# A change to a kernel

A Trainium2 kernel in Tile for eight cores. Each change is traced through the code before it is run; then its result is given, and at the end why.

## The inputs

From the reference program:

~~~python
kernel_name = 'mk_recurrent_d2_jaxref_r8_aeaab0'
~~~

The reference program's inputs, by name, type and shape, before any split over the cores:

~~~text
L0_attn_hidden_states: bfloat16 [2, 512, 256]
L0_attn_Wq: bfloat16 [256, 256]
L0_attn_Wk: bfloat16 [256, 64]
L0_attn_Wv: bfloat16 [256, 64]
L0_attn_Wo: bfloat16 [256, 256]
L0_ffn_w_gate_up: bfloat16 [2048, 256]
L0_ffn_w_down: bfloat16 [256, 1024]
L1_attn_W_in: bfloat16 [768, 256]
L1_attn_b_in: bfloat16 [768]
L1_attn_W_out: bfloat16 [256, 256]
L1_attn_b_out: bfloat16 [256]
L1_ffn_router_w: bfloat16 [256, 8]
L1_ffn_gate_w: bfloat16 [8, 256, 512]
L1_ffn_up_w: bfloat16 [8, 256, 512]
L1_ffn_down_w: bfloat16 [8, 512, 256]
~~~

## The kernel

This version passes the check below.

~~~python
import numpy as np
import ml_dtypes
from concourse import mybir
import concourse.bass as bass
BF = mybir.dt.bfloat16
F32 = mybir.dt.float32
F16 = mybir.dt.float16
U32 = mybir.dt.uint32
ALU = mybir.AluOpType
AX = mybir.AxisListType
ACTF = mybir.ActivationFunctionType
ENG = mybir.EngineType
THETA = 10000.0
def input_shard_spec():
    return {"L0_attn_hidden_states": ("core_a", None, None)}
def _tables():
    f0 = 1.0 / THETA ** (np.arange(0, 8, 2, dtype=np.float32) / 8.0)
    pos = np.arange(512, dtype=np.float32)
    ang = pos[:, None] * np.repeat(f0, 2)[None, :]
    sg8 = np.where(np.arange(8) % 2 == 0, -1.0, 1.0)[None, :]
    cs0 = np.concatenate([np.cos(ang), np.ones((512, 8)), np.sin(ang) * sg8], axis=1).astype(np.float32)
    f1 = 1.0 / THETA ** (np.arange(0, 128, 2, dtype=np.float32) / 128.0)
    a1 = pos[:, None] * np.repeat(f1, 2)[None, :]
    c1, s1 = np.cos(a1), np.sin(a1) * np.where(np.arange(128) % 2 == 0, -1.0, 1.0)[None, :]
    own = np.zeros((8, 128, 4 * 128 + 8), np.float32)
    for r in range(8):
        t = slice((r % 4) * 128, (r % 4) * 128 + 128)
        own[r, :, 0:128] = c1[t].T
        own[r, :, 128:256] = s1[t].T
        own[r, :, 256:384] = c1[t]
        own[r, :, 384:512] = s1[t]
        own[r, :, 512 + (r // 4) * 4: 516 + (r // 4) * 4] = 1.0
    cst = np.zeros((128, 128 + 8), np.float32)
    cst[:, 0:128] = np.eye(128)
    cst[:, 128:136] = np.arange(8)[None, :]
    bf = ml_dtypes.bfloat16
    return cs0, own.reshape(8 * 128, 520).astype(bf), cst.astype(bf)
def kernel(tc, ins, outs):
    nc = tc.nc
    V, A, G, T, S = nc.vector, nc.scalar, nc.gpsimd, nc.tensor, nc.sync
    cs0_np, own_np, cst_np = _tables()
    cs0_d = nc.inline_tensor(cs0_np, name="cs0_tab")
    own_d = nc.inline_tensor(own_np, name="own_tab")
    cst_d = nc.inline_tensor(cst_np, name="cst_tab")
    x = ins["L0_attn_hidden_states"][:, :, :].rearrange("b s d -> (b s) d")
    out = outs[0]
    with tc.sbuf_pool(name="c", bufs=1) as cp, tc.sbuf_pool(name="w", bufs=2) as wp, \
            tc.psum_pool(name="ps", bufs=1) as pp, \
            tc.manual_schedule(engines={ENG.PE, ENG.Activation, ENG.DVE, ENG.Pool, ENG.SP}):
        bank = {"S": 4, "T": 3, "mo": 1}
        def ps(tag, shape, dt=F32):
            return pp.tile(shape, dt, name=tag, tag=tag, bufs=bank[tag])
        pidp = T.partition_id()
        dum = cp.tile([128, 8], F32, name="dum")
        V.memset(dum[:], 0.0)
        A.activation(dum[:, 0:4], dum[:, 4:8], ACTF.Exp)
        xb = cp.tile([128, 4, 256], BF, name="xb")
        S.dma_start(out=xb[:], in_=x.rearrange("(a p) d -> p a d", p=128))
        xT = cp.tile([128, 2, 512], BF, name="xT")
        S.dma_start_transpose(out=xT[:], in_=x)
        wkv = cp.tile([128, 2, 160], BF, name="wkv")
        wq = cp.tile([128, 2, 384], BF, name="wq")
        A.dma_start(out=wkv[:, :, 0:64], in_=ins["L0_attn_Wk"].rearrange("(k p) c -> p k c", p=128))
        A.dma_start(out=wkv[:, :, 96:160], in_=ins["L0_attn_Wv"].rearrange("(k p) c -> p k c", p=128))
        A.dma_start(out=wq[:, :, 0:256], in_=ins["L0_attn_Wq"].rearrange("(k p) c -> p k c", p=128))
        cst = cp.tile([128, 136], BF, name="cst")
        S.dma_start(out=cst[:], in_=cst_d[:, :])
        rpk = cp.tile([128, 4, 24], F32, name="rpk")
        S.dma_start(out=rpk[:], in_=cs0_d[:, :].rearrange("(a p) c -> p a c", p=128))
        wguT = cp.tile([128, 2, 2048], BF, name="wguT")
        wgu = ins["L0_ffn_w_gate_up"]
        for c in range(2):
            for g in (0, 1024):
                S.dma_start_transpose(out=wguT[:, :, g + c * 512:g + c * 512 + 512], in_=wgu[g + c * 512:g + c * 512 + 512, :])
        wdT = cp.tile([128, 8, 256], BF, name="wdT")
        S.dma_start_transpose(out=wdT[:], in_=ins["L0_ffn_w_down"][:, :])
        winT = cp.tile([128, 2, 768], BF, name="winT")
        S.dma_start_transpose(out=winT[:], in_=ins["L1_attn_W_in"][:, :])
        woT = cp.tile([128, 2, 256], BF, name="woT")
        S.dma_start_transpose(out=woT[:], in_=ins["L1_attn_W_out"][:, :])
        wo = cp.tile([128, 2, 256], BF, name="wo")
        S.dma_start(out=wo[:], in_=ins["L0_attn_Wo"].rearrange("(k p) c -> p k c", p=128))
        bpad = cp.tile([1, 1024 + 128], BF, name="bpad")
        S.dma_start(out=bpad[0:1, 0:768], in_=ins["L1_attn_b_in"].rearrange("(o n) -> o n", o=1))
        S.dma_start(out=bpad[0:1, 768:1024], in_=ins["L1_attn_b_out"].rearrange("(o n) -> o n", o=1))
        rw = cp.tile([128, 2, 8], BF, name="rw")
        S.dma_start(out=rw[:], in_=ins["L1_ffn_router_w"].rearrange("(k p) e -> p k e", p=128))
        pids = S.partition_id()
        own = cp.tile([128, 520], BF, name="own")
        S.dma_start(out=own[:], in_=own_d[bass.ds(pids * 128, 128), :])
        gw = [cp.tile([128, 2, 512], BF, name=f"gw{e}") for e in range(8)]
        uw = [cp.tile([128, 2, 512], BF, name=f"uw{e}") for e in range(8)]
        dw = [cp.tile([128, 4, 256], BF, name=f"dw{e}") for e in range(8)]
        for e in range(8):
            S.dma_start(out=gw[e][:], in_=ins["L1_ffn_gate_w"][e].rearrange("(k p) i -> p k i", p=128))
            S.dma_start(out=uw[e][:], in_=ins["L1_ffn_up_w"][e].rearrange("(k p) i -> p k i", p=128))
            S.dma_start(out=dw[e][:], in_=ins["L1_ffn_down_w"][e].rearrange("(k p) i -> p k i", p=128))
        idb = cst[:, 0:128]
        meanw = cp.tile([128, 128], BF, name="meanw")
        V.memset(meanw[:], 1.0 / 256)
        zz = cp.tile([128, 512], BF, name="zz")
        V.memset(zz[:], 1.0)
        onesb = cp.tile([1, 128], BF, name="onesb")
        V.memset(onesb[:], 1.0)
        mhalf = cp.tile([128, 4], F32, name="mhalf")
        V.memset(mhalf[:], -0.5)
        kx = cp.tile([128, 16, 64], BF, name="kx")
        V.memset(kx[:], 0.0)
        V.memset(kx[:, :, 48:49], 1.0)
        negm = cp.tile([128, 8, 128], BF, name="negm")
        V.memset(negm[:], 0.0)
        qx = cp.tile([128, 2, 4, 2, 64], BF, name="qx")
        G.memset(qx[:], 0.0)
        ve = cp.tile([128, 4, 4, 33], BF, name="ve")
        G.memset(ve[:], 1.0)
        pidv = V.partition_id()
        own_v = pidv % 4
        def warm(n, tag):
            wt = ps(tag, [128, 512])
            for _ in range(n):
                T.matmul(wt[:], lhsT=meanw[:], rhs=zz[:], start=True, stop=True)
        warm(6, "S")
        for w, lo, n in ((wkv, 64, 4), (wq, 256, 16)):
            for o in range(2):
                G.tensor_copy(w[:, :, lo + o:lo + n * 8:2].rearrange("p k (h d) -> p k h d", d=4),
                              w[:, :, 0:n * 16].rearrange("p k (h d) -> p k h d", d=16)[:, :, :, 1 - o:8:2])
        ssq = cp.tile([128, 4], F32, name="ssq")
        for i in range(4):
            sqd = wp.tile([128, 256], BF, name=f"sqd{i % 2}")
            if i % 2:
                A.activation(sqd[:], xb[:, i, :], ACTF.Square, scale=1.0 / 16, accum_out=ssq[:, i:i + 1])
            else:
                V.scalar_tensor_tensor(out=sqd[:], in0=xb[:, i, :], scalar=1.0 / 256, in1=xb[:, i, :], op0=ALU.mult, op1=ALU.mult, accum_out=ssq[:, i:i + 1])
        xo = cp.tile([128, 256], BF, name="xo")
        V.tensor_copy(xo[:].unsqueeze(1), xb[:, bass.ds(own_v, 1), :])
        mps = ps("mo", [128, 4])
        for i in range(4):
            for k in range(2):
                T.matmul(mps[:, i:i + 1], lhsT=xT[:, k, i * 128:(i + 1) * 128], rhs=meanw[:, 0:1], start=k == 0, stop=k == 1)
        csk = ps("S", [128, 160])
        for k in range(2):
            T.matmul(csk[:], lhsT=meanw[:], rhs=wkv[:, k, :], start=k == 0, stop=k == 1)
        kvp = [ps("T", [128, 2, 160]) for _ in range(2)]
        for i in range(4):
            for k in range(2):
                T.matmul(kvp[i // 2][:, i % 2, :], lhsT=xT[:, k, i * 128:(i + 1) * 128], rhs=wkv[:, k, :], start=k == 0, stop=k == 1)
        csq = ps("S", [128, 384])
        for k in range(2):
            T.matmul(csq[:], lhsT=meanw[:], rhs=wq[:, k, :], start=k == 0, stop=k == 1)
        qps = ps("S", [128, 384])
        for k in range(2):
            T.matmul(qps[:], lhsT=xT[:, k, bass.ds((pidp % 4) * 128, 128)], rhs=wq[:, k, :], start=k == 0, stop=k == 1)
        warm(8, "S")
        cs = cp.tile([128, 160], F32, name="cs")
        A.activation(cs[:], csk[:], ACTF.Copy, scale=256.0)
        cq = cp.tile([128, 384], F32, name="cq")
        A.activation(cq[:], csq[:], ACTF.Copy, scale=256.0)
        sc = cp.tile([128, 4, 2], F32, name="sc")
        rs, nmr = sc[:, :, 0], sc[:, :, 1]
        nm = cp.tile([128, 4], F32, name="nm")
        V.tensor_scalar(out=nm[:], in0=mps[:], scalar1=-1.0, scalar2=None, op0=ALU.mult)
        m2 = cp.tile([128, 4], F32, name="m2")
        V.scalar_tensor_tensor(out=m2[:], in0=nm[:], scalar=-1.0, in1=nm[:], op0=ALU.mult, op1=ALU.mult)
        var = cp.tile([128, 4], F32, name="var")
        V.scalar_tensor_tensor(out=var[:], in0=ssq[:], scalar=1e-5, in1=m2[:], op0=ALU.add, op1=ALU.add)
        G.tensor_tensor(out=rs, in0=var[:], in1=mhalf[:], op=ALU.pow)
        nmo = cp.tile([128, 1], F32, name="nmo")
        V.tensor_copy(nmo[:], nm[:, bass.ds(own_v, 1)])
        kvu = cp.tile([128, 4, 96], F32, name="kvu")
        def fold(i):
            V.scalar_tensor_tensor(out=kvu[:, i, :], in0=cs[:, 0:96], scalar=nm[:, i:i + 1], in1=kvp[i // 2][:, i % 2, 0:96], op0=ALU.mult, op1=ALU.add)
        fold(0)
        fold(1)
        fold(2)
        V.tensor_tensor(out=nmr, in0=nm[:], in1=rs, op=ALU.mult)
        fold(3)
        own2 = cp.tile([128, 2], F32, name="own2")
        V.tensor_copy(own2[:].unsqueeze(1), sc[:, bass.ds(own_v, 1), :])
        rk = cp.tile([128, 4, 24], F32, name="rk")
        V.tensor_tensor(out=rk[:], in0=rpk[:], in1=rs.unsqueeze(2).broadcast_to([128, 4, 24]), op=ALU.mult)
        xn = cp.tile([128, 256], F32, name="xn")
        xh = cp.tile([128, 2, 256], BF, name="xh")
        G.tensor_scalar(out=xn[:], in0=xo[:], scalar1=own2[:, 0:1], scalar2=own2[:, 1:2], op0=ALU.mult, op1=ALU.add)
        A.activation(xh[:, 0, :], xo[:], ACTF.Identity, scale=own2[:, 0:1], bias=own2[:, 1:2])
        G.tensor_tensor(out=xh[:, 1, :], in0=xn[:], in1=xh[:, 0, :], op=ALU.subtract)
        xhT = cp.tile([128, 4, 128], BF, name="xhT")
        xhp = ps("mo", [128, 4, 128], BF)
        for u in range(2):
            for k in range(2):
                T.transpose(xhp[:, u * 2 + k, :], xh[:, u, k * 128:(k + 1) * 128], idb)
        vr = cp.tile([128, 4, 64], F32, name="vr")
        for i in range(4):
            A.activation(vr[:, i, :], kvp[i // 2][:, i % 2, 96:160], ACTF.Copy, scale=sc[:, i, 0:1])
        kn = cp.tile([128, 4, 4, 16], F32, name="kn")
        ks = cp.tile([128, 4, 4, 8], F32, name="ks")
        qn = cp.tile([128, 16, 16], F32, name="qn")
        qs = cp.tile([128, 16, 8], F32, name="qs")
        qu = cp.tile([128, 384], F32, name="qu")
        rq = cp.tile([128, 24], F32, name="rq")
        knf = kn[:].rearrange("p t v d -> p (t v) d")
        qxf = qx[:].rearrange("p a j u c -> p (a j) (u c)")
        qv = [qn[:, vp * 8:vp * 8 + 8, :].rearrange("p (u j) d -> p j u d", u=2) for vp in range(2)]
        V.tensor_tensor(out=kn[:], in0=kvu[:, :, 0:64].rearrange("p t (v d) -> p t v d", d=16), in1=rk[:, :, 0:16].unsqueeze(2).broadcast_to([128, 4, 4, 16]), op=ALU.mult)
        V.tensor_tensor(out=ks[:], in0=kvu[:, :, 64:96].rearrange("p t (v d) -> p t v d", d=8), in1=rk[:, :, 16:24].unsqueeze(2).broadcast_to([128, 4, 4, 8]), op=ALU.mult)
        V.tensor_scalar(out=rq[:].unsqueeze(1), in0=rk[:, bass.ds(own_v, 1), :], scalar1=0.25, scalar2=None, op0=ALU.mult)
        V.tensor_tensor(out=kn[:, :, :, 0:8], in0=kn[:, :, :, 0:8], in1=ks[:], op=ALU.add)
        V.scalar_tensor_tensor(out=qu[:], in0=cq[:], scalar=nmo[:], in1=qps[:], op0=ALU.mult, op1=ALU.add)
        A.copy(kx[:, :, 0:16], knf)
        A.copy(xhT[:], xhp[:])
        G.tensor_copy(kx[:, :, 16:32], kx[:, :, 0:16])
        V.tensor_tensor(out=qn[:], in0=qu[:, 0:256].rearrange("p (h d) -> p h d", d=16), in1=rq[:, 0:16].unsqueeze(1).broadcast_to([128, 16, 16]), op=ALU.mult)
        V.tensor_tensor(out=qs[:], in0=qu[:, 256:384].rearrange("p (h d) -> p h d", d=8), in1=rq[:, 16:24].unsqueeze(1).broadcast_to([128, 16, 8]), op=ALU.mult)
        V.tensor_tensor(out=kx[:, :, 32:48], in0=knf, in1=kx[:, :, 0:16], op=ALU.subtract)
        for vp in range(2):
            hs = slice(vp * 8, vp * 8 + 8)
            V.tensor_tensor(out=qn[:, hs, 0:8], in0=qn[:, hs, 0:8], in1=qs[:, hs, :], op=ALU.add)
        V.tensor_copy(qx[:, 0, :, :, 0:16], qv[0])
        A.copy(qx[:, 0, :, :, 32:48], qv[0])
        A.copy(qx[:, 1, :, :, 0:16], qv[1])
        A.copy(qx[:, 1, :, :, 32:48], qv[1])
        for vp in range(2):
            V.tensor_tensor(out=qx[:, vp, :, :, 16:32], in0=qv[vp], in1=qx[:, vp, :, :, 0:16], op=ALU.subtract)
        vn = cp.tile([128, 4, 64], F32, name="vn")
        G.tensor_tensor(out=vn[:], in0=cs[:, 96:160].unsqueeze(1).broadcast_to([128, 4, 64]), in1=nmr.unsqueeze(2).broadcast_to([128, 4, 64]), op=ALU.mult)
        G.tensor_tensor(out=vn[:], in0=vn[:], in1=vr[:], op=ALU.add)
        vv = vn[:].rearrange("p t (v d) -> p t v d", v=4)
        G.tensor_copy(ve[:, :, :, 0:16], vv)
        G.tensor_tensor(out=ve[:, :, :, 16:32], in0=vv, in1=ve[:, :, :, 0:16], op=ALU.subtract)
        h0 = cp.tile([128, 2, 8, 128], BF, name="h0")
        fg, fth = {}, {}
        def ffn(c, part=None):
            if part != 1:
                fg[c] = ps("T", [128, 4, 128])
            for s in range(4):
                if part is not None and s // 2 != part:
                    continue
                o = (s // 2) * 1024 + (c * 2 + s % 2) * 128
                for u in range(4):
                    T.matmul(fg[c][:, s, :], lhsT=wguT[:, u % 2, o:o + 128], rhs=xhT[:, u, :], start=u == 0, stop=u == 3)
        def ffn_act(c):
            th = wp.tile([128, 2, 128], F32, name="th", bufs=4)
            A.activation(th[:], fg[c][:, 0:2, :], ACTF.Tanh, scale=0.5)
            gs = wp.tile([128, 2, 128], F32, name="gs", bufs=4)
            A.copy(gs[:], fg[c][:, 0:2, :])
            fth[c] = th, gs
        def ffn_mul(c):
            th, gs = fth[c]
            V.scalar_tensor_tensor(out=th[:], in0=th[:], scalar=1.0, in1=fg[c][:, 2:4, :], op0=ALU.add, op1=ALU.mult)
            hf = wp.tile([128, 2, 128], F32, name="hf")
            G.tensor_tensor(out=hf[:], in0=th[:], in1=gs[:], op=ALU.mult)
            cc = slice(c * 2, c * 2 + 2)
            G.tensor_copy(h0[:, 0, cc, :], hf[:])
            G.tensor_tensor(out=h0[:, 1, cc, :], in0=hf[:], in1=h0[:, 0, cc, :], op=ALU.subtract)
        kT = cp.tile([128, 2, 512], BF, name="kT")
        kxf = kx[:].rearrange("p (t v) c -> p t (v c)", v=4)
        qT = cp.tile([128, 8, 128], BF, name="qT")
        q2 = cp.tile([128, 8, 128], BF, name="q2")
        atT = cp.tile([128, 2, 2, 128], BF, name="atT")
        rc = cp.tile([128, 16], F32, name="rc")
        af = cp.tile([128, 16, 16], F32, name="af")
        ah = cp.tile([128, 2, 2, 128], BF, name="ah")
        sS, opsT, pT = {}, {}, {}
        mo = [None]
        def strip(u):
            return slice(64 * u, 64 * u + 64)
        def kTr(vp, cp_):
            ktp = ps("S", [128, 512], BF)
            for t in range(4):
                T.transpose(ktp[:, t * 128:(t + 1) * 128], kxf[:, t, vp * 128:(vp + 1) * 128], idb)
            cp_(kT[:, vp, :], ktp[:])
        def qTr(vp):
            qtp = ps("S", [128, 4, 128], BF)
            for j in range(4):
                T.transpose(qtp[:, j, :], qxf[:, vp * 4 + j, :], idb)
            V.tensor_copy(qT[:, vp * 4:vp * 4 + 4, :], qtp[:])
        def Smm(w):
            if w > 7:
                return
            for u in range(2):
                sS[w, u] = ps("S", [128, 512])
                T.matmul(sS[w, u][:], lhsT=qT[strip(u), w, :], rhs=kT[strip(u), w // 4, :], start=True, stop=True, tile_position=(64 * u, 0))
        def mx(w, u):
            if w > 7:
                return
            V.tensor_reduce(out=negm[:, w, 64 * u + 48:64 * u + 49], in_=sS[w, u][:], axis=AX.X, op=ALU.max, negate=True)
        def aug(w):
            if w > 7:
                return
            if mo[0] is None:
                mo[0] = ps("mo", [128, 512])
            mp = mo[0][:, 384:512]
            T.matmul(mp, lhsT=idb, rhs=qT[:, w, :], start=True, stop=False)
            T.matmul(mp, lhsT=negm[:, w, :], rhs=idb, start=False, stop=True)
            A.copy(q2[:, w, :], mp)
        sT = {}
        def st(w):
            if w > 7:
                return
            sT[w] = [ps("T", [128, 4, 128]) for _ in range(2)]
            for t in range(4):
                for u in range(2):
                    T.matmul(sT[w][u][:, t, :], lhsT=kT[strip(u), w // 4, t * 128:(t + 1) * 128], rhs=q2[strip(u), w, :], start=True, stop=True, tile_position=(64 * u, 0))
        def ex(w, u):
            pT[w, u] = wp.tile([128, 4, 128], F16, name="pT", tag="pT", bufs=6)
            A.activation(pT[w, u][:], sT[w][u][:], ACTF.Exp)
        def pv(w):
            if w < 0:
                return
            vp, j = w // 4, w % 4
            if j == 0:
                opsT[vp] = mo[0][:, 0:264].rearrange("p (h c) -> p h c", c=33)
            for u in range(2):
                for t in range(4):
                    T.matmul(opsT[vp][:, u * 4 + j, :], lhsT=pT[w, u][:, t, :], rhs=ve[:, t, vp * 2 + u, :], start=t == 0, stop=t == 3)
        def norm(vp):
            o = opsT[vp]
            hs = slice(vp * 8, vp * 8 + 8)
            V.reciprocal(rc[:, hs], o[:, :, 32])
            V.tensor_reduce(out=af[:, hs, :], in_=o[:, :, 0:32].rearrange("p h (s d) -> p h d s", s=2), axis=AX.X, op=ALU.add)
            E = V if vp else G
            E.tensor_tensor(out=af[:, hs, :], in0=af[:, hs, :], in1=rc[:, hs].unsqueeze(2).broadcast_to([128, 8, 16]), op=ALU.mult)
            avf = af[:, hs, :].rearrange("p h d -> p (h d)")
            E.tensor_copy(ah[:, vp, 0, :], avf)
            E.tensor_tensor(out=ah[:, vp, 1, :], in0=avf, in1=ah[:, vp, 0, :], op=ALU.subtract)
        def normT(vp):
            tp = ps("S", [128, 2, 128], BF)
            for u in range(2):
                T.transpose(tp[:, u, :], ah[:, vp, u, :], idb)
            (V.tensor_copy if vp else A.copy)(atT[:, vp], tp[:])
        f0 = [None]
        def down(c):
            if c == 0:
                f0[0] = ps("S", [128, 256])
            for b in (c * 2, c * 2 + 1):
                for u in range(2):
                    T.matmul(f0[0][:], lhsT=h0[:, u, b, :], rhs=wdT[:, b, :], start=u + b == 0, stop=u == 1 and b == 7)
        ffn(0)
        kTr(0, A.copy)
        ffn_act(0)
        ffn(1)
        qTr(0)
        ffn(2, 0)
        Smm(0)
        ffn(2, 1)
        ffn_act(1)
        ffn_act(2)
        ffn_mul(0)
        mx(0, 0)
        Smm(1)
        ffn(3, 0)
        mx(0, 1)
        aug(0)
        ffn_mul(1)
        ffn_mul(2)
        ffn(3, 1)
        mx(1, 0)
        mx(1, 1)
        st(0)
        kTr(1, V.tensor_copy)
        qTr(1)
        Smm(2)
        ffn_act(3)
        ffn_mul(3)
        for w in range(8):
            mx(w + 2, 0)
            mx(w + 2, 1)
            ex(w, 0)
            pv(w - 1)
            aug(w + 1)
            Smm(w + 3)
            st(w + 1)
            ex(w, 1)
            if w == 4:
                norm(0)
            if w == 5:
                down(0)
            if w == 6:
                normT(0)
                down(1)
                down(2)
        down(3)
        pv(7)
        A.activation(dum[:, 0:4], dum[:, 4:8], ACTF.Silu)
        norm(1)
        s0 = ps("S", [128, 256])
        for u in range(2):
            T.matmul(s0[:], lhsT=atT[:, 0, u, :], rhs=wo[:, 0, :], start=u == 0, stop=False)
        g0 = cp.tile([128, 256], F32, name="g0")
        A.activation(g0[:], f0[0][:], ACTF.Silu, scale=0.5)
        normT(1)
        for u in range(2):
            T.matmul(s0[:], lhsT=atT[:, 1, u, :], rhs=wo[:, 1, :], start=False, stop=u == 1)
        x1 = cp.tile([128, 256], F32, name="x1")
        V.tensor_tensor(out=x1[:], in0=s0[:], in1=g0[:], op=ALU.mult)
        V.tensor_tensor(out=x1[:], in0=x1[:], in1=xo[:], op=ALU.add)
        st1 = cp.tile([128, 6], F32, name="st1")
        mv1 = cp.tile([128, 2], F32, name="mv1")
        rs1 = cp.tile([128, 1], F32, name="rs1")
        V.bn_stats(out=st1[:], in_=x1[:])
        V.bn_aggr(out=mv1[:], in_=st1[:])
        V.tensor_scalar(out=rs1[:], in0=mv1[:, 1:2], scalar1=1e-5, scalar2=None, op0=ALU.add)
        G.tensor_tensor(out=rs1[:], in0=rs1[:], in1=mhalf[:, 0:1], op=ALU.pow)
        xn1 = cp.tile([128, 256], BF, name="xn1")
        V.tensor_scalar(out=xn1[:], in0=x1[:], scalar1=mv1[:, 0:1], scalar2=rs1[:], op0=ALU.subtract, op1=ALU.mult)
        t1 = ps("S", [128, 2, 128], BF)
        for k in range(2):
            T.transpose(t1[:, k, :], xn1[:, k * 128:(k + 1) * 128], idb)
        x1T = cp.tile([128, 2, 128], BF, name="x1T")
        A.copy(x1T[:], t1[:])
        xnf = cp.tile([128, 256], F32, name="xnf")
        V.tensor_scalar(out=xnf[:], in0=x1[:], scalar1=mv1[:, 0:1], scalar2=rs1[:], op0=ALU.subtract, op1=ALU.mult)
        xl1 = cp.tile([128, 256], BF, name="xl1")
        V.tensor_tensor(out=xl1[:], in0=xnf[:], in1=xn1[:], op=ALU.subtract)
        l1T = cp.tile([128, 2, 128], BF, name="l1T")
        acc = cp.tile([128, 256], F32, name="acc")
        mk = cp.tile([128, 8], F32, name="mk")
        gps, ups, hhs = {}, {}, {}
        def GU(e):
            gps[e], ups[e] = ps("S", [128, 4, 128]), ps("T", [128, 4, 128])
            for p, w in ((gps[e], gw[e]), (ups[e], uw[e])):
                for b in range(4):
                    for k in range(2):
                        T.matmul(p[:, b, :], lhsT=w[:, k, b * 128:(b + 1) * 128], rhs=x1T[:, k, :], start=k == 0, stop=k == 1)
            sg = wp.tile([128, 4, 128], BF, name="sg1")
            A.activation(sg[:], gps[e][:], ACTF.Silu)
            hhs[e] = wp.tile([128, 4, 128], BF, name="hh")
            V.tensor_tensor(out=hhs[e][:], in0=ups[e][:], in1=sg[:], op=ALU.mult)
        dop = {}
        def D(e):
            dop[e] = ps("S", [128, 256])
            for b in range(4):
                T.matmul(dop[e][:], lhsT=hhs[e][:, b, :], rhs=dw[e][:, b, :], start=b == 0, stop=b == 3)
        def ACC(e):
            if e == 0:
                V.tensor_scalar(out=acc[:], in0=dop[e][:], scalar1=mk[:, 0:1], scalar2=None, op0=ALU.mult)
            else:
                V.scalar_tensor_tensor(out=acc[:], in0=dop[e][:], scalar=mk[:, e:e + 1], in1=acc[:], op0=ALU.mult, op1=ALU.add)
        GU(0)
        t2 = ps("T", [128, 2, 128], BF)
        for k in range(2):
            T.transpose(t2[:, k, :], xl1[:, k * 128:(k + 1) * 128], idb)
        V.tensor_copy(l1T[:], t2[:])
        kv = ps("mo", [128, 512])
        for k in range(2):
            T.matmul(kv[:], lhsT=x1T[:, k, :], rhs=winT[:, k, 256:768], start=k == 0, stop=False)
        T.matmul(kv[:], lhsT=onesb[:], rhs=bpad[0:1, 256:768], start=False, stop=True)
        lg = ps("T", [128, 8])
        for u, z in enumerate((x1T, l1T)):
            for k in range(2):
                T.matmul(lg[:], lhsT=z[:, k, :], rhs=rw[:, k, :], start=u + k == 0, stop=u + k == 2)
        lgs = cp.tile([128, 8], F32, name="lgs")
        V.tensor_copy(lgs[:], lg[:])
        mxv = cp.tile([128, 8], F32, name="mxv")
        V.max(out=mxv[:], in_=lgs[:])
        mi = cp.tile([128, 8], U32, name="mi")
        V.max_index(out=mi[:], in_max=mxv[:], in_values=lgs[:])
        mif = cp.tile([128, 1], F32, name="mif")
        V.tensor_copy(mif[:], mi[:, 0:1])
        pr = cp.tile([128, 1], F32, name="pr")
        A.activation(pr[:], mxv[:, 0:1], ACTF.Tanh, scale=0.5)
        ksq = cp.tile([128, 256], BF, name="ksq")
        ss = cp.tile([128, 1], F32, name="ss")
        A.activation(ksq[:], kv[:, 0:256], ACTF.Square, accum_out=ss[:])
        vt = cp.tile([128, 256], BF, name="vt")
        A.copy(vt[:], kv[:, 256:512])
        wb = cp.tile([128, 1], BF, name="wb")
        G.tensor_scalar(out=ss[:], in0=ss[:], scalar1=1e-24, scalar2=None, op0=ALU.max)
        G.tensor_tensor(out=wb[:], in0=ss[:], in1=mhalf[:, 0:1], op=ALU.pow)
        GU(1)
        V.tensor_scalar(out=pr[:], in0=pr[:], scalar1=0.5, scalar2=0.5, op0=ALU.mult, op1=ALU.add)
        V.tensor_scalar(out=mk[:], in0=cst[:, 128:136], scalar1=mif[:], scalar2=pr[:], op0=ALU.is_equal, op1=ALU.mult)
        D(0)
        vs = cp.tile([128, 128], BF, name="vs")
        vc = cp.tile([128, 128], BF, name="vc")
        G.tensor_tensor(out=vs[:], in0=vt[:, 0:128], in1=own[:, 384:512], op=ALU.mult)
        G.tensor_tensor(out=vc[:], in0=vt[:, 0:128], in1=own[:, 256:384], op=ALU.mult)
        p1 = cp.tile([128, 256], BF, name="p1")
        p2 = cp.tile([128, 128], BF, name="p2")
        ACC(0)
        V.tensor_tensor(out=p1[:, 128:256], in0=kv[:, 128:256], in1=vt[:, 128:256], op=ALU.mult)
        V.tensor_tensor(out=p2[:, 0:128:2], in0=kv[:, 1:128:2], in1=vs[:, 0:128:2], op=ALU.mult)
        V.tensor_tensor(out=p2[:, 1:128:2], in0=kv[:, 0:128:2], in1=vs[:, 1:128:2], op=ALU.mult)
        V.tensor_tensor(out=p1[:, 0:128], in0=kv[:, 0:128], in1=vc[:], op=ALU.mult)
        GU(2)
        aps = ps("mo", [128, 2])
        T.matmul(aps[:, 0:1], lhsT=p1[:, 0:128], rhs=wb[:], start=True, stop=False)
        T.matmul(aps[:, 0:1], lhsT=p2[:], rhs=wb[:], start=False, stop=True)
        T.matmul(aps[:, 1:2], lhsT=p1[:, 128:256], rhs=wb[:], start=True, stop=True)
        D(1)
        am = cp.tile([128, 2], F32, name="am")
        V.tensor_copy(am[:], aps[:])
        ACC(1)
        aall = cp.tile([128, 8, 2], F32, name="aall")
        with tc.collective(replica_groups=[list(range(8))], shared_outs=[aall[:]], sems=1) as cc:
            (recv,) = cc.sems
            inc = cc.remote_dma_broadcast_einops(aall[:], am[:], remote_sem=recv, repeat="R p f -> S p R f")
            cc.wait_inc(recv, inc, acquire=[aall[:]])
        wqs = cp.tile([128, 2, 128], BF, name="wqs")
        G.tensor_copy(wqs[:, :, 0:128:2], winT[:, :, 1:128:2])
        G.tensor_copy(wqs[:, :, 1:128:2], winT[:, :, 0:128:2])
        G.tensor_copy(bpad[0:1, 1024:1152:2], bpad[0:1, 1:128:2])
        G.tensor_copy(bpad[0:1, 1025:1152:2], bpad[0:1, 0:128:2])
        GU(3)
        D(2)
        ACC(2)
        GU(4)
        D(3)
        ACC(3)
        qq = ps("T", [128, 3, 128])
        for i, (w, b) in enumerate(((lambda k: winT[:, k, 0:128], bpad[0:1, 0:128]), (lambda k: winT[:, k, 128:256], bpad[0:1, 128:256]), (lambda k: wqs[:, k, :], bpad[0:1, 1024:1152]))):
            for k in range(2):
                T.matmul(qq[:, i, :], lhsT=w(k), rhs=x1T[:, k, :], start=k == 0, stop=False)
            T.matmul(qq[:, i, :], lhsT=b, rhs=onesb[:], start=False, stop=True)
        qr = cp.tile([128, 2, 128], BF, name="qr")
        qt = cp.tile([128, 2, 128], BF, name="qt")
        V.tensor_tensor(out=qt[:, 0, :], in0=qq[:, 0, :], in1=own[:, 0:128], op=ALU.mult)
        V.tensor_tensor(out=qt[:, 1, :], in0=qq[:, 2, :], in1=own[:, 128:256], op=ALU.mult)
        A.copy(qr[:, 1, :], qq[:, 1, :])
        V.tensor_tensor(out=qr[:, 0, :], in0=qt[:, 0, :], in1=qt[:, 1, :], op=ALU.add)
        GU(5)
        D(4)
        ACC(4)
        GU(6)
        D(5)
        ACC(5)
        asum = cp.tile([128, 2], F32, name="asum")
        atmp = cp.tile([128, 8, 2], F32, name="atmp")
        V.tensor_tensor(out=atmp[:], in0=aall[:], in1=own[:, 512:520].unsqueeze(2).broadcast_to([128, 8, 2]), op=ALU.mult)
        V.tensor_reduce(out=asum[:], in_=atmp[:].rearrange("p r f -> p f r"), axis=AX.X, op=ALU.add)
        qa = cp.tile([128, 2, 128], BF, name="qa")
        for k in range(2):
            V.tensor_scalar(out=qa[:, k, :], in0=qr[:, k, :], scalar1=asum[:, k:k + 1], scalar2=None, op0=ALU.mult)
        GU(7)
        D(6)
        ACC(6)
        yp = ps("mo", [128, 256])
        T.matmul(yp[:], lhsT=idb, rhs=xn1[:], start=True, stop=False)
        T.matmul(yp[:], lhsT=onesb[:], rhs=bpad[0:1, 768:1024], start=False, stop=False)
        for k in range(2):
            T.matmul(yp[:], lhsT=qa[:, k, :], rhs=woT[:, k, :], start=False, stop=k == 1)
        D(7)
        ACC(7)
        g1 = cp.tile([128, 256], F32, name="g1")
        A.activation(g1[:], acc[:], ACTF.Silu)
        fin = cp.tile([128, 256], F32, name="fin")
        V.tensor_tensor(out=fin[:], in0=yp[:], in1=g1[:], op=ALU.mult)
        res = cp.tile([128, 256], BF, name="res")
        V.tensor_tensor(out=res[:], in0=fin[:], in1=x1[:], op=ALU.add)
        every = cp.tile([128, 8, 256], BF, name="every")
        with tc.collective(replica_groups=[list(range(8))], shared_outs=[every[:]], sems=1) as cc:
            (recv,) = cc.sems
            inc = cc.remote_dma_broadcast_einops(every[:], res[:], remote_sem=recv, repeat="R p f -> S p R f")
            cc.wait_inc(recv, inc, acquire=[every[:]])
        S.dma_start(out=out.rearrange("b s d -> (b s) d").rearrange("(r p) f -> p r f", p=128), in_=every[:])
~~~

## The check

Each version is built for the chip and then run in the instruction-level simulator with its race detector on. The run must end, and the outputs must be finite and agree with the reference within bounds. A version can fail by a data race, a semaphore race, a deadlock, NaN or inf, wrong values, a read of memory that it has not written, or a refusal by the build. The simulator fills memory that was never written with NaN and refuses most reads of bytes that still belong to an earlier tile. Tile gives a tile its slot at its first write; tiles of one tag take their slots in the order in which the code first writes them, while other ready work may be reordered; a deadlock over slots is found when the kernel is built.

## Change 1, to the kernel above

~~~diff
--- before.py
+++ after.py
@@ -336,40 +336,44 @@
                     T.matmul(f0[0][:], lhsT=h0[:, u, b, :], rhs=wdT[:, b, :], start=u + b == 0, stop=u == 1 and b == 7)
         ffn(0)
         kTr(0, A.copy)
+        qTr(0)
         ffn_act(0)
-        ffn(1)
-        qTr(0)
-        ffn(2, 0)
+        ffn_mul(0)
+        ffn(1, 0)
         Smm(0)
-        ffn(2, 1)
+        ffn(1, 1)
         ffn_act(1)
-        ffn_act(2)
-        ffn_mul(0)
         mx(0, 0)
         Smm(1)
-        ffn(3, 0)
+        ffn(2, 0)
         mx(0, 1)
         aug(0)
+        ffn(2, 1)
         ffn_mul(1)
-        ffn_mul(2)
-        ffn(3, 1)
+        st(0)
+        ffn_act(2)
         mx(1, 0)
         mx(1, 1)
-        st(0)
+        ffn_mul(2)
         kTr(1, V.tensor_copy)
         qTr(1)
         Smm(2)
-        ffn_act(3)
-        ffn_mul(3)
+        ffn(3, 0)
+        aug(1)
         for w in range(8):
             mx(w + 2, 0)
+            if w == 0:
+                ffn(3, 1)
             mx(w + 2, 1)
             ex(w, 0)
             pv(w - 1)
-            aug(w + 1)
             Smm(w + 3)
             st(w + 1)
+            aug(w + 2)
             ex(w, 1)
+            if w == 0:
+                ffn_act(3)
+                ffn_mul(3)
             if w == 4:
                 norm(0)
             if w == 5:
~~~

### Trace

1. The diff, hunk line by line.
- Prologue: `qTr(0)` moves ahead of `ffn_act(0)` (tag "S", `qT[:, 0:4]`).
- `ffn_mul(0)` moves up to directly follow `ffn_act(0)` (DVE, Pool, `h0` blocks 0, 1).
- `ffn(1)` is split into parts 0 and 1 around `Smm(0)`. `ffn(2)` is split later, around `mx(0, 1)` and `aug(0)`.
- `st(0)` moves between `ffn_mul(1)` and `ffn_act(2)` (two tag "T" tiles).
- `ffn(3, 0)` moves after `Smm(2)` (one "T" tile), and `aug(1)` follows it (tile `mo`, `q2[:, 1]`).
- Loop: `ffn(3, 1)` runs at w = 0 after `mx(2, 0)`. `aug(w + 1)` is removed, and `aug(w + 2)` is added after `st(w + 1)` and before `ex(w, 1)`. `ffn_act(3)` and `ffn_mul(3)` run at w = 0 after `ex(0, 1)`.

2. The split of `ffn(c)`. `if part != 1: fg[c] = ps("T", ...)` makes the tile in part 0 only, and part 1 fills s = 2, 3 of the same tile. `ffn_act` reads `fg[c][:, 0:2, :]` and `ffn_mul` reads `2:4`. Parts (1,0), (1,1), then act 1; (2,0), (2,1), then act 2; (3,0), (3,1), then act 3: every slice is written before it is read. Between two parts, `Smm` and `aug` write other banks, so no `start=True` of theirs touches the open `fg` bank. Each s group also closes at u = 3 before the next starts. This closes.

3. `qTr(0)` moved up. It reads `qxf`, which the `qx` copies and subtractions write well before `ffn(0)` in the code. The tag "S" has four slots. Its earlier tiles are `warm`, `csk`, `csq`, `qps`, `warm`, then `kTr(0)`, and all their readers (`cs`, `cq`, `qu`, and the copy into `kT`) are already written above. Nothing waits on a later reader.

4. Tag "S" for the rest. After `qTr(0)` come `Smm(0)` (2), `Smm(1)` (2), `kTr(1)`, `qTr(1)`, `Smm(2)` (2), `Smm(3)` (2). `kTr(1)` and `qTr(1)` take slots freed by `mx(0, 0)` and `mx(0, 1)`. `Smm(2)` takes those freed by `mx(1, 0)` and `mx(1, 1)`. `Smm(3)` takes the slots of `kTr(1)` and `qTr(1)`, freed by their DVE copies. All those readers precede in the code, so "S" is clean.

5. Does `aug` find its data in the new order? `aug(1)` needs `negm[:, 1]` from `mx(1, *)`, which is earlier. `aug(2)` at w = 0 needs `mx(2, 0)` and `mx(2, 1)`, both at the head of that trip. `st(w + 1)` needs `q2[:, w + 1]`: at w = 0 from the `aug(1)` in the prologue, at w = 3 from `aug(4)` in trip 2, at w = 6 from `aug(7)` in trip 5. `aug(8)` and `aug(9)` return at `w > 7`. The data is there.

6. The bank of `mo`. `aug` writes columns 384 to 511 and `pv` columns 0 to 263. `aug`'s `start=True` clears the written bits of the bank, but the Trainium skill's page on PSUM says only bits, not data, are cleared, and every `pv` group is closed by t = 3 before `aug` is issued. The finished sums stay.

7. Tag "T", three slots, by hand. `kvp0`, `kvp1`, `fg0` fill the three. `fg1` takes the slot of `kvp0` and `fg2` that of `kvp1` (readers `fold` and `vr`, all above). `st(0)` makes `sT[0][0]`, taking the slot of `fg0` after `ffn_mul(0)`, and `sT[0][1]`, taking that of `fg1` after `ffn_mul(1)`. Both readers precede `st(0)`. `ffn(3, 0)` makes `fg3` in the slot of `fg2`, after `ffn_mul(2)`, also earlier. On entry to the loop the slots hold `sT[0][0]`, `sT[0][1]` and `fg3`.

8. Trip w = 0: can `st(1)` get two "T" slots? Its first matmul writes `sT[1][0]`, its second `sT[1][1]`. The readers of the held tiles are `ex(0, 0)` for `sT[0][0]`, `ex(0, 1)` for `sT[0][1]`, and `ffn_act(3)` with `ffn_mul(3)` for `fg3`. `ex(0, 0)` precedes, so `sT[1][0]` gets a slot. `sT[1][1]` needs `ex(0, 1)`, or else the release of `fg3`, whose ScalarE readers come after `ex(0, 1)`.

9. What stands before `ex(0, 1)` on ScalarE? The order there is `ex(0, 0)`, then `A.copy(q2[:, w, :], mp)` of `aug(2)`, then `ex(0, 1)`, then `ffn_act(3)`. That copy reads `mp`, written by the two matmuls of `aug(2)`. On TensorE the order is `Smm(3)`, `st(1)`, `aug(2)`. `tc.manual_schedule(engines={ENG.PE, ENG.Activation, ...})` names both engines, so by its name the written order is the order on them.

10. The circle: `st(1)`'s second matmul waits for `ex(0, 1)`; `ex(0, 1)` stands behind the copy of `aug(2)`; the copy waits for `aug(2)`'s matmuls; these stand behind `st(1)`. The Trainium skill's TensorE page says matmuls start and complete in program order, and the PSUM page calls ScalarE strict FIFO, so the engines open no way round.

11. Why the earlier version had none: `ffn_act(3)` and `ffn_mul(3)` stood before the loop, leaving a third slot for `st(1)`, and `aug(w + 1)` preceded `st(w + 1)` on TensorE. A middle trip of the new code, w = 3, would also be free: `sT[4][0]` takes the spare slot and `sT[4][1]` the one freed by `ex(3, 0)`. Only w = 0, with `fg3` still held, closes the circle.

12. Remaining places: `th` and `gs` have four buffers for four c values, and `h0` is complete before `down(3)`. No fault there.

13. Forecast: a slot cycle at w = 0 between `st(1)`, `aug(2)` and `ex(0, 1)`, met when the kernel is built. The one reservation is that a scheduler free to lift `aug(2)` or `ex(0, 1)` forward would escape it, which the manual schedule speaks against.

Verdict before the run: it deadlocks (chance of passing: 8 in 100).

### Result

The version deadlocked.

~~~text
concourse.bass_interp.DeadlockException: Deadlock detected!
Tile T_510 (needed by I-512, InstMatmult from kernel.py::302) is waiting for a slot of tag 'T' (without tag= or offset=, a tile's tag is its name) of pool 'ps' (bufs=3); all of that tag's slots are held by T_445, T_481, T_509.
If the tiles on a line above must be live at the same time, raise bufs= for their tag or give some of them another tag.
Core 0, ins I-513, InstMatmult from kernel.py::302 deadlocked waiting for instruction I-512, InstMatmult from kernel.py::302 to start in instruction I-513
Core 0, ins I-514, InstMatmult from kernel.py::302 deadlocked waiting for instruction I-512, InstMatmult from kernel.py::302 to start in instruction I-514
Core 0, ins I-517, InstMatmult from kernel.py::302 deadlocked waiting for instruction I-513, InstMatmult from kernels/tile_own_6
~~~

## Trying a fix

Steps 8 to 10 found this circle. By creation order T_510 is likely `sT[1][1]`, beside T_509, with T_445 as `sT[0][1]` and T_481 as `fg3`. The last printed line is cut. `ex(w, 1)` must precede the copy of `aug(w + 2)` on ScalarE.

~~~diff
--- before.py
+++ after.py
@@ -370,6 +370,6 @@
             Smm(w + 3)
             st(w + 1)
+            ex(w, 1)
             aug(w + 2)
-            ex(w, 1)
             if w == 0:
                 ffn_act(3)
~~~

At w = 0 `ex(0, 1)` now waits only for `st(0)`, so it frees the slot for `sT[1][1]`; `aug(2)` and its copy follow. At w = 1 `st(2)` takes the slots of `fg3` and `sT[1][0]`, both released by earlier work. `q2[:, 2]` is still copied one trip before `st(2)`. The patch adds no tile; the remaining risk is a later fault that the build's stop concealed. Chance of passing: 93 in 100.

The patched version passed the check.

The run confirms that the swap cures the deadlock; the patched version was not run on a chip. The patch gives up, in every trip with an `aug(w + 2)`, its copy's place ahead of `ex(w, 1)`, though only w = 0 needed that. "`ex(w, 1)` must precede" is too strong: moving `ffn_act(3)` and `ffn_mul(3)` ahead of that copy would also free a slot.

## Why change 1 failed

The code and the build's message give tag "T" three slots. That written order is kept on the engines named in `tc.manual_schedule` is inferred from the code, and both runs agree with it. Before the change, `ffn_act(3)` and `ffn_mul(3)` stood before the loop, which left a slot for `st(1)`, and `aug(w + 1)` preceded `st(w + 1)` on TensorE, so its copy did not wait for `st(w + 1)`.

On a chip. The build stops while the instructions are being ordered, so no program exists and nothing reaches a chip.

The trace in hindsight. Step 10 decided it, resting on the slot counts of steps 7 and 8 and the ScalarE order of step 9. Step 9 inferred the kept order from the name `tc.manual_schedule`. The deadlock supports that inference and settles the doubt of step 13, that a scheduler might lift `aug(2)` or `ex(0, 1)` forward: it did not. Step 11's count for w = 3 also holds. Neither the trace nor the patched version's run showed a second fault.

To carry over. When a reordering under a manual schedule moves a pool tile's first write, its last readers or work ahead of those readers, count the tag's slots at each later first write, and check that the reader which frees the next slot does not stand, on its own engine, behind work that waits for anything ordered after that write.
